# Cross-attention software pipeline: score matmuls of both token tiles issued together, with the per-step order of the PE, ScalarE, VectorE and GpSimd streams rearranged to match

A Trainium2 kernel in raw Bass, reviewed for correctness before it was run.

## The reference

~~~python
import numpy as np
import jax
import jax.numpy as jnp
def _softmax(x, axis=-1):
    return jax.nn.softmax(x, axis=axis)
def _gelu(x):
    return jax.nn.gelu(x, approximate=True)
def _silu(x):
    return jax.nn.silu(x)
def _sigmoid(x):
    return jax.nn.sigmoid(x)
def _layernorm(x, axis=-1, eps=1e-05):
    m = jnp.mean(x, axis=axis, keepdims=True)
    v = jnp.var(x, axis=axis, keepdims=True)
    return (x - m) / jnp.sqrt(v + eps)
def _scatter_add(tgt, idx, src, axis=0):
    return tgt.at[idx].add(src)
def _segment_sum(src, seg, n):
    return jax.ops.segment_sum(src, seg, n)
kernel_name = 'mk_xattn_ffn_d1_seqx_r8_98c636'
def setup_inputs(seed: int=0):
    np.random.seed(seed)
    _w = jnp.asarray
    def _rec_inputs():
        import jax
        import jax.numpy as jnp
        _rk = jax.random.key(seed)
        x = -0.000125 + 0.9999 * jax.random.normal(jax.random.fold_in(_rk, 1), (4, 256, 128), jnp.float32)
        _lenS = 256 - jax.random.randint(jax.random.fold_in(_rk, 7), (4,), 0, max(1, 256 // 4) + 1, jnp.int32)
        _lenS2 = 512 - jax.random.randint(jax.random.fold_in(_rk, 8), (4,), 0, max(1, 512 // 4) + 1, jnp.int32)
        _ctx_2048P = jax.random.normal(jax.random.fold_in(_rk, 11), (4, 16, 256), jnp.float32)
        _ctx_2048c = jax.random.dirichlet(jax.random.fold_in(_rk, 511), 0.3 * jnp.ones((16,), jnp.float32), (4, 512))
        _ctx_2048t = jnp.einsum('bsk,bkd->bsd', _ctx_2048c, _ctx_2048P)
        _ctx_2048t = _ctx_2048t * jax.lax.rsqrt(jnp.mean(jnp.square(_ctx_2048t)) + 1e-12) * 0.953939
        ctx_2048 = -1.39393e-06 + 0.999914 * (_ctx_2048t + 0.3 * jax.random.normal(jax.random.fold_in(_rk, 611), (4, 512, 256), jnp.float32))
        return (x, ctx_2048)
    x, ctx_2048 = _rec_inputs()
    def _L0_xattn_setup():
        import jax, jax.numpy as jnp
        import numpy as np
        B, N, DIM = (8, 512, 128)
        M, CTX = (32, 256)
        HEADS, DH = (16, 64)
        INNER = HEADS * DH
        EPS = 1e-06
        def _split_heads(t):
            b, n, _ = t.shape
            return t.reshape(b, n, HEADS, DH).transpose(0, 2, 1, 3)
        key = jax.random.key(seed)
        ks = jax.random.split(key, 6)
        x = jax.random.normal(ks[0], (B, N, DIM), dtype=jnp.float32)
        context = jax.random.normal(ks[1], (B, M, CTX), dtype=jnp.float32)
        Wq = jax.random.normal(ks[2], (DIM, INNER), dtype=jnp.float32) / np.sqrt(DIM)
        Wkv = jax.random.normal(ks[3], (CTX, 2 * INNER), dtype=jnp.float32) / np.sqrt(CTX)
        null_kv = jax.random.normal(ks[4], (2, DH), dtype=jnp.float32) / np.sqrt(2.0)
        Wout = jax.random.normal(ks[5], (INNER, DIM), dtype=jnp.float32) / np.sqrt(INNER)
        ln_scale = jnp.ones((DIM,), dtype=jnp.float32)
        ln_bias = jnp.zeros((DIM,), dtype=jnp.float32)
        return {'x': x, 'context': context, 'Wq': Wq, 'Wkv': Wkv, 'null_kv': null_kv, 'Wout': Wout, 'ln_scale': ln_scale, 'ln_bias': ln_bias}
    _L0_xattn_all = _L0_xattn_setup()
    _L0_xattn_in = {k: v for k, v in _L0_xattn_all.items() if k in ('Wq', 'Wkv', 'null_kv', 'Wout', 'ln_scale', 'ln_bias')}
    del _L0_xattn_all
    def _L0_ffn_setup():
        import jax, jax.numpy as jnp
        import numpy as np
        D = 128
        H = 16
        KV = 8
        HD = D // H
        M = 448
        E = 8
        TOPK = 2
        EPS = 1e-06
        ROPE_THETA = 10000.0
        def _rmsnorm(x, w, eps=EPS):
            xf = x.astype(jnp.float32)
            var = jnp.mean(xf * xf, axis=-1, keepdims=True)
            return (xf * jax.lax.rsqrt(var + eps)).astype(x.dtype) * w
        def _rope(q, k):
            S = q.shape[1]
            inv_freq = 1.0 / ROPE_THETA ** (jnp.arange(0, HD, 2, dtype=jnp.float32) / HD)
            ang = jnp.arange(S, dtype=jnp.float32)[:, None] * inv_freq[None, :]
            cos = jnp.concatenate([jnp.cos(ang), jnp.cos(ang)], axis=-1)[None, :, None, :]
            sin = jnp.concatenate([jnp.sin(ang), jnp.sin(ang)], axis=-1)[None, :, None, :]
            def rot_half(t):
                t1, t2 = jnp.split(t, 2, axis=-1)
                return jnp.concatenate([-t2, t1], axis=-1)
            return (q * cos + rot_half(q) * sin, k * cos + rot_half(k) * sin)
        key = jax.random.key(seed)
        ks = jax.random.split(key, 12)
        s = 0.02
        B, S = (2, 128)
        return {'x': jax.random.normal(ks[0], (B, S, D), jnp.float32), 'ln1_w': jnp.ones((D,), jnp.float32), 'ln2_w': jnp.ones((D,), jnp.float32), 'wq': jax.random.normal(ks[1], (D, H * HD), jnp.float32) * s, 'wk': jax.random.normal(ks[2], (D, KV * HD), jnp.float32) * s, 'wv': jax.random.normal(ks[3], (D, KV * HD), jnp.float32) * s, 'wo': jax.random.normal(ks[4], (H * HD, D), jnp.float32) * s, 'router_w': jax.random.normal(ks[5], (D, E), jnp.float32) * s, 'w_gate': jax.random.normal(ks[6], (E, D, M), jnp.float32) * s, 'w_up': jax.random.normal(ks[7], (E, D, M), jnp.float32) * s, 'w_down': jax.random.normal(ks[8], (E, M, D), jnp.float32) * s}
    _L0_ffn_all = _L0_ffn_setup()
    _L0_ffn_in = {k: v for k, v in _L0_ffn_all.items() if k in ('ln1_w', 'ln2_w', 'wq', 'wk', 'wv', 'wo', 'router_w', 'w_gate', 'w_up', 'w_down')}
    del _L0_ffn_all
    return {'x': x, 'ctx_2048': ctx_2048, 'L0_xattn_Wq': _L0_xattn_in['Wq'], 'L0_xattn_Wkv': _L0_xattn_in['Wkv'], 'L0_xattn_null_kv': _L0_xattn_in['null_kv'], 'L0_xattn_Wout': _L0_xattn_in['Wout'], 'L0_xattn_ln_scale': _L0_xattn_in['ln_scale'], 'L0_xattn_ln_bias': _L0_xattn_in['ln_bias'], 'L0_ffn_ln1_w': _L0_ffn_in['ln1_w'], 'L0_ffn_ln2_w': _L0_ffn_in['ln2_w'], 'L0_ffn_wq': _L0_ffn_in['wq'], 'L0_ffn_wk': _L0_ffn_in['wk'], 'L0_ffn_wv': _L0_ffn_in['wv'], 'L0_ffn_wo': _L0_ffn_in['wo'], 'L0_ffn_router_w': _L0_ffn_in['router_w'], 'L0_ffn_w_gate': _L0_ffn_in['w_gate'], 'L0_ffn_w_up': _L0_ffn_in['w_up'], 'L0_ffn_w_down': _L0_ffn_in['w_down']}
def reference(x, ctx_2048, L0_xattn_Wq, L0_xattn_Wkv, L0_xattn_null_kv, L0_xattn_Wout, L0_xattn_ln_scale, L0_xattn_ln_bias, L0_ffn_ln1_w, L0_ffn_ln2_w, L0_ffn_wq, L0_ffn_wk, L0_ffn_wv, L0_ffn_wo, L0_ffn_router_w, L0_ffn_w_gate, L0_ffn_w_up, L0_ffn_w_down):
    import jax
    import jax.numpy as jnp
    def _L0_xattn_ref(x, context, Wq, Wkv, null_kv, Wout, ln_scale, ln_bias):
        import jax, jax.numpy as jnp
        import numpy as np
        B, N, DIM = (8, 512, 128)
        M, CTX = (32, 256)
        HEADS, DH = (16, 64)
        INNER = HEADS * DH
        EPS = 1e-06
        def _split_heads(t):
            b, n, _ = t.shape
            return t.reshape(b, n, HEADS, DH).transpose(0, 2, 1, 3)
        scale = DH ** (-0.5)
        b = x.shape[0]
        q = _split_heads(jnp.einsum('bnd,df->bnf', x, Wq))
        kv = jnp.einsum('bmc,cf->bmf', context, Wkv)
        k, v = jnp.split(kv, 2, axis=-1)
        k, v = (_split_heads(k), _split_heads(v))
        nk = jnp.broadcast_to(null_kv[0], (b, HEADS, 1, DH))
        nv = jnp.broadcast_to(null_kv[1], (b, HEADS, 1, DH))
        k = jnp.concatenate((nk, k), axis=-2)
        v = jnp.concatenate((nv, v), axis=-2)
        q = q * scale
        sim = jnp.einsum('bhid,bhjd->bhij', q, k)
        attn = jax.nn.softmax(sim, axis=-1)
        out = jnp.einsum('bhij,bhjd->bhid', attn, v)
        out = out.transpose(0, 2, 1, 3).reshape(b, -1, INNER)
        out = jnp.einsum('bnf,fd->bnd', out, Wout)
        mu = jnp.mean(out, axis=-1, keepdims=True)
        var = jnp.var(out, axis=-1, keepdims=True)
        out = (out - mu) * jax.lax.rsqrt(var + EPS) * ln_scale + ln_bias
        return out
    def _L0_ffn_ref(x, ln1_w, ln2_w, wq, wk, wv, wo, router_w, w_gate, w_up, w_down):
        import jax, jax.numpy as jnp
        import numpy as np
        D = 128
        H = 16
        KV = 8
        HD = D // H
        M = 448
        E = 8
        TOPK = 2
        EPS = 1e-06
        ROPE_THETA = 10000.0
        def _rmsnorm(x, w, eps=EPS):
            xf = x.astype(jnp.float32)
            var = jnp.mean(xf * xf, axis=-1, keepdims=True)
            return (xf * jax.lax.rsqrt(var + eps)).astype(x.dtype) * w
        def _rope(q, k):
            S = q.shape[1]
            inv_freq = 1.0 / ROPE_THETA ** (jnp.arange(0, HD, 2, dtype=jnp.float32) / HD)
            ang = jnp.arange(S, dtype=jnp.float32)[:, None] * inv_freq[None, :]
            cos = jnp.concatenate([jnp.cos(ang), jnp.cos(ang)], axis=-1)[None, :, None, :]
            sin = jnp.concatenate([jnp.sin(ang), jnp.sin(ang)], axis=-1)[None, :, None, :]
            def rot_half(t):
                t1, t2 = jnp.split(t, 2, axis=-1)
                return jnp.concatenate([-t2, t1], axis=-1)
            return (q * cos + rot_half(q) * sin, k * cos + rot_half(k) * sin)
        B, S, _ = x.shape
        h = _rmsnorm(x, ln1_w)
        q = (h @ wq).reshape(B, S, H, HD)
        k = (h @ wk).reshape(B, S, KV, HD)
        v = (h @ wv).reshape(B, S, KV, HD)
        q, k = _rope(q, k)
        rep = H // KV
        k = jnp.repeat(k, rep, axis=2)
        v = jnp.repeat(v, rep, axis=2)
        scores = jnp.einsum('bqhd,bkhd->bhqk', q, k) / jnp.sqrt(jnp.float32(HD))
        causal = jnp.tril(jnp.ones((S, S), bool))
        scores = jnp.where(causal[None, None], scores, jnp.finfo(scores.dtype).min)
        attn = jax.nn.softmax(scores, axis=-1)
        ao = jnp.einsum('bhqk,bkhd->bqhd', attn, v).reshape(B, S, H * HD)
        x = x + ao @ wo
        h = _rmsnorm(x, ln2_w)
        logits = h @ router_w
        probs = jax.nn.softmax(logits, axis=-1)
        topv, topi = jax.lax.top_k(probs, TOPK)
        topv = topv / jnp.sum(topv, axis=-1, keepdims=True)
        weights = jnp.sum(jax.nn.one_hot(topi, E, dtype=h.dtype) * topv[..., None], axis=-2)
        gate = jnp.einsum('bsd,edm->bsem', h, w_gate)
        up = jnp.einsum('bsd,edm->bsem', h, w_up)
        act = jax.nn.silu(gate) * up * weights[..., None]
        moe = jnp.einsum('bsem,emd->bsd', act, w_down)
        return x + moe
    x = x + _L0_xattn_ref(_layernorm(x, axis=-1), ctx_2048, L0_xattn_Wq, L0_xattn_Wkv, L0_xattn_null_kv, L0_xattn_Wout, L0_xattn_ln_scale, L0_xattn_ln_bias)
    x = x + _L0_ffn_ref(_layernorm(x, axis=-1), L0_ffn_ln1_w, L0_ffn_ln2_w, L0_ffn_wq, L0_ffn_wk, L0_ffn_wv, L0_ffn_wo, L0_ffn_router_w, L0_ffn_w_gate, L0_ffn_w_up, L0_ffn_w_down)
    return x
_drawn_inputs = setup_inputs
def setup_inputs(seed=0):
    import zlib
    import numpy as np
    out = dict(_drawn_inputs(seed))
    spreads = {'L0_xattn_ln_scale': (1.0, 0.2),
     'L0_xattn_ln_bias': (0.0, 0.1),
     'L0_ffn_ln1_w': (1.0, 0.6),
     'L0_ffn_ln2_w': (1.0, 0.6)}
    factors = {'L0_xattn_null_kv': 8.0,
     'L0_ffn_wq': 8.0,
     'L0_ffn_wk': 8.0,
     'L0_ffn_wv': 3.926,
     'L0_ffn_wo': 3.835,
     'L0_ffn_router_w': 8.0,
     'L0_ffn_w_gate': 8.0,
     'L0_ffn_w_up': 8.0,
     'L0_ffn_w_down': 8.0}
    for name, (base, spread) in spreads.items():
        noise = np.random.default_rng([zlib.crc32(name.encode()), seed]).standard_normal(out[name].shape)
        drawn = base * np.exp(spread * noise) if base else spread * noise
        out[name] = jnp.asarray(drawn.astype(out[name].dtype))
    for name, factor in factors.items():
        out[name] = (out[name] * factor).astype(out[name].dtype)
    return out
~~~

## The kernel before

This version passed the check below.

Parts that the change does not touch are left out, as marked.

~~~python
from contextlib import ExitStack
import concourse.bass as bass
from concourse import mybir
F32 = mybir.dt.float32
F32R = mybir.dt.float32r
BF16 = mybir.dt.bfloat16
U32 = mybir.dt.uint32
ALU = mybir.AluOpType
ACT = mybir.ActivationFunctionType
AX_X = mybir.AxisListType.X
P = 128
BANK = 512
B, N, D = 4, 256, 128
TOK = B * N
TT = TOK // P
QT = N // P
M, C = 512, 256
KT = M // P
CT = C // P
H, DH = 16, 64
INNER = H * DH
X_SCALE = DH ** -0.5
PROJ = 5
FH, KV, HD = 16, 8, 8
REP = FH // KV
F_SCALE = float(HD) ** -0.5
E, HID = 8, 448
PAIRS = E // 2
SLABS = 2 * HID // P
CH = TOK // BANK
LN_EPS, RMS_EPS = 1e-5, 1e-6
MASKED = -1e30
# ... lines 33 to 46 left out
HP = H // 2
NP = B * HP
# ... lines 49 to 67 left out
FIRST = [("c", 0, 0), ("c", 1, 0), ("k", 0, 0), ("k", 1, 0), ("k", 2, 0),
         ("v", 0, 0), ("v", 0, 1), ("v", 0, 2), ("v", 0, 3), ("k", 3, 0)]
def first_heads(act, k, n, src):
# ... lines 71 to 74 left out
    elif kind == "k":
        last = act.activation(k.keys_hi[:, i, :], src[:, :], ACT.Copy)
    else:
        last = act.activation(values_of(k, i, t, 0), by_head(src[:, :]), ACT.Copy)
    last.then_inc(k.first_hi, 1)
def first_tails(dve, k, n, src):
# ... lines 81 to 84 left out
    elif kind == "k":
        last = dve.tensor_tensor(k.keys_lo[:, i, :], src[:, :], f(k.keys_hi[:, i, :]), ALU.subtract)
    else:
        last = dve.tensor_tensor(values_of(k, i, t, 1), by_head(src[:, :]), f(values_of(k, i, t, 0)), ALU.subtract)
    last.then_inc(k.first_lo, 1)
def load_and_split(nc, k, dram):
    with ExitStack() as ctx:
        def sb(name, shape, dt=F32):
            return ctx.enter_context(nc.sbuf_tensor(name, shape, dt))
        def sem(name):
            return ctx.enter_context(nc.semaphore(name))
# ... lines 96 to 108 left out
        pT = [ctx.enter_context(nc.psum_tensor(f"p_xnT{i}", [P, BANK], F32)) for i in range(2)]
        proj_bank = [ctx.enter_context(nc.psum_tensor(f"p_proj{i}", [P, BANK], F32)) for i in range(4)]
        pS0 = ctx.enter_context(nc.psum_tensor("p_s0", [P, TT, H], F32))
        pU = ctx.enter_context(nc.psum_tensor("p_u", [H, D], F32))
# ... lines 113 to 123 left out
        KEY_COLS, VALUE_COLS = slice(0, INNER), slice(INNER, 2 * INNER)
# ... lines 125 to 273 left out
def project_qkv(pe, k, b, out):
    pe.wait_ge(k.hT_lo_s, b + 1)
    for t in range(QT):
        cols = slice(t * P, (t + 1) * P)
        for m, (x, w) in enumerate(((k.hT_hi, k.wqkv_hi), (k.hT_lo, k.wqkv_hi), (k.hT_hi, k.wqkv_lo))):
            last = pe.matmul(out[:, t * N:(t + 1) * N], x[:, cols], w[:, :], start=m == 0, stop=m == 2)
    last.then_inc(k.qkv_ps, 1)
# ... lines 281 to 368 left out
def cross_attention(nc, k, dram):
    with ExitStack() as ctx:
        def sb(name, shape, dt=F32):
            return ctx.enter_context(nc.sbuf_tensor(name, shape, dt))
        def sem(name):
            return ctx.enter_context(nc.semaphore(name))
        def bank(name):
            return ctx.enter_context(nc.psum_tensor(name, [P, BANK], F32))
        O_KEPT = 6
        q_hi, q_lo = (sb(f"q_{s}", [P, 2, N], F32R) for s in ("hi", "lo"))
        neg_max, bias, d0, e0, row_sum, total, rinv = (
            sb(n, [P, QT, H]) for n in ("neg_max", "bias", "d0", "e0", "row_sum", "total", "rinv"))
# ... lines 381 to 392 left out
        bias_in, w_in, tables_in = sem("bias_in"), sem("w_in"), sem("tables_in")
        q_ps, q_hi_s, q_lo_s = sem("q_ps"), sem("q_hi_s"), sem("q_lo_s")
        s_ps, max_s, bias_s, d0_s = (sem(n) for n in ("s_ps", "max_s", "bias_s", "d0_s"))
        p_exp, e0_s, total_s, rinv_s, p0_s, p_norm_s = (
            sem(n) for n in ("p_exp", "e0_s", "total_s", "rinv_s", "p0_s", "p_norm_s"))
        t_ps, t_hi_s, t_lo_s = sem("t_ps"), sem("t_hi_s"), sem("t_lo_s")
        o_ps, o_raw_s, o_sum_s, o_hi_s, o_lo_s = sem("o_ps"), sem("o_raw_s"), sem("o_sum_s"), sem("o_hi_s"), sem("o_lo_s")
        p0_ps, p0_copied, p0_lo_s, y_ps, y_first = (
            sem(n) for n in ("p0_ps", "p0_copied", "p0_lo_s", "y_ps", "y_first"))
        c_ps, c_hi_s, c_lo_s = sem("c_ps"), sem("c_hi_s"), sem("c_lo_s")
        k_ps, k_hi_s, k_lo_s = sem("k_ps"), sem("k_hi_s"), sem("k_lo_s")
        v_ps, v_raw_s, v_hi_s, v_lo_s = sem("v_ps"), sem("v_raw_s"), sem("v_hi_s"), sem("v_lo_s")
        AHEAD = HP // 2
        QUART = 4
        STEPS = range(-2, NP + 3)
        def unit_at(g):
            n = g + AHEAD
            return n if g >= 0 and n < NP else None
        def context_at(g):
            return g // HP + 1 if g >= 0 and g % HP == AHEAD - 1 and g // HP + 1 < B else None
        def after_context(g):
            return g >= 1 and context_at(g - 1) is not None
# ... lines 415 to 424 left out
        def values_late(s):
            return after_context(s) or nulls_at(s) is not None or any(finishing(s, step) is not None for step in (Y_TURN, H_TURN, QKV))
        def score_bank(G, i):
            return s_bank[(2 * G + i) % 4]
        def rows(i):
            return slice(i * DH, (i + 1) * DH)
        def columns(g):
# ... lines 432 to 456 left out
        def _(pe):
            def project_q(g):
# ... lines 459 to 463 left out
                elif g >= 1:
                    pe.wait_ge(q_lo_s, g)
                for i, (w, x) in enumerate(((k.wq_hi, k.xnT_hi), (k.wq_hi, k.xnT_lo), (k.wq_lo, k.xnT_hi))):
                    last = pe.matmul(unit_bank[:, 0:N], w[:, columns(g), :].rearrange("p h d -> p (h d)"), x[:, b * N:(b + 1) * N],
                                     start=i == 0, stop=i == 2)
                last.then_inc(q_ps, 1)
            def keys_unit(g):
                n = unit_at(g)
                if n is None:
                    return
                pe.wait_ge(q_lo_s, g + 2)
                if n // HP >= 1:
                    pe.wait_ge(c_lo_s, n // HP * CT)
                project(pe, k, "k", n % HP, 0, unit_bank).then_inc(k_ps, 1)
            def values_unit(g):
                n = unit_at(g)
                if n is None:
                    return
                pe.wait_ge(k_lo_s, g + 1)
                project(pe, k, "v", n % HP // KT, n % KT, unit_bank).then_inc(v_ps, 1)
            def context_unit(g, i):
                b = context_at(g)
                if b is None:
                    return
                if i == 0:
                    pe.wait_ge(k.ctx_in, (b + 1) * 16)
                    pe.wait_ge(q_lo_s, g + 3)
                else:
                    pe.wait_ge(c_lo_s, (b - 1) * CT + 1)
                project(pe, k, "c", i, 0, unit_bank).then_inc(c_ps, 1)
            def scores(g, t):
                if not 0 <= g < NP:
                    return
                G = 2 * g + t
                if t == 0:
                    pe.wait_ge(q_lo_s, g + 1)
                    if g >= AHEAD:
                        pe.wait_ge(k_lo_s, g - AHEAD + 1)
                if G >= 2:
                    pe.wait_ge(p_exp, 2 * G - 2)
                for m, (q, keys) in enumerate(((q_hi, k.keys_hi), (q_lo, k.keys_hi), (q_hi, k.keys_lo))):
                    for i in range(2):
                        last = pe.matmul(score_bank(G, i)[:, :], q[rows(i), g % 2, t * P:(t + 1) * P], keys[rows(i), g % HP, :],
                                         start=m == 0, stop=m == 2)
                        if m == 2:
                            last.then_inc(s_ps, 1)
            def transpose_probs(g, i, half):
                if not 0 <= g < NP:
                    return
                n = 4 * g + 2 * i + half
                pe.wait_ge(p_norm_s, 4 * g + 2 + 2 * i)
                if n >= 2:
                    pe.wait_ge(t_lo_s, n - 1)
                for j in range(2):
                    for t in range(QT):
                        kt = 2 * half + j
                        last = pe.transpose(t_bank[half][:, j * N + t * P:j * N + (t + 1) * P],
                                            probs[:, g % 2, i, t, kt * P:(kt + 1) * P], k.ident[:, :])
                last.then_inc(t_ps, 1)
            def third_user_read(s):
                if nulls_at(s) is not None:
                    pe.wait_ge(p0_copied, nulls_at(s) + 1)
                if finishing(s, Y_TURN) is not None:
                    pe.wait_ge(k.y_tok_s, finishing(s, Y_TURN) + 1)
                if finishing(s, H_TURN) is not None:
                    pe.wait_ge(k.hT_s, finishing(s, H_TURN) + 1)
                if finishing(s, QKV) is not None:
                    pe.wait_ge(k.qkv_s, finishing(s, QKV) + 1)
            def weighted_values(g, i):
                if not 0 <= g < NP:
                    return
                pe.wait_ge(t_lo_s, 4 * g + 2 * i + 2)
                if i == 0 and g >= AHEAD and g % AHEAD == 0:
                    pe.wait_ge(v_lo_s, g)
                if 2 * g + i >= 1:
# ... lines 539 to 544 left out
                for kt in range(KT):
                    for n, x in enumerate((pT_hi, pT_lo)):
                        last = pe.matmul(o_part, k.vals[:, kt, 2 * (g % HP) + i, :], x[:, i, kt, :],
                                         start=kt == 0 and n == 0, stop=kt == KT - 1 and n == 1)
                last.then_inc(o_ps, 1)
            def project_out(s):
# ... lines 551 to 559 left out
                for j in range(QUART):
                    g = QUART * m + j
                    h = 2 * (g % HP)
                    for n, (w, x) in enumerate(((k.wout_hi, o_hi), (k.wout_hi, o_lo), (k.wout_lo, o_hi))):
                        last = pe.matmul(y_part, w[:, g % HP, :], x[:, g % O_KEPT, :], start=j == 0 and n == 0,
                                         stop=m % 2 == 0 and j == QUART - 1 and n == 2)
                if m % 2 == 1:
                    for n, (w, x) in enumerate(((k.u_hi, p0T_hi), (k.u_hi, p0T_lo), (k.u_lo, p0T_hi))):
                        last = pe.matmul(y_part, w[:, :], x[:, :], start=False, stop=n == 2)
                last.then_inc(y_ps, 1)
            def null_probs(s):
                b = nulls_at(s)
                if b is None:
                    return
                pe.wait_ge(p0_s, (b + 1) * HP * QT)
                pe.wait_ge(o_raw_s, min(2 * s, 2 * NP))
                for t in range(QT):
                    last = pe.transpose(out_bank[0:H, t * P:(t + 1) * P], p0[:, b * QT + t, :], k.ident[:, :])
                last.then_inc(p0_ps, 1)
            def finish_batch(s):
                if not any(finishing(s, step) is not None for step in (Y_TURN, H_TURN, QKV)):
                    return
                pe.wait_ge(o_raw_s, min(2 * s, 2 * NP))
                if s > NP:
                    third_user_read(s - 1)
                if finishing(s, Y_TURN) is not None:
                    turn_y(pe, k, finishing(s, Y_TURN), out_bank)
                if finishing(s, H_TURN) is not None:
                    turn_h(pe, k, finishing(s, H_TURN), y_part)
                if finishing(s, QKV) is not None:
                    project_qkv(pe, k, finishing(s, QKV), out_bank)
            for s in STEPS:
                transpose_probs(s - 1, 1, 1)
                if not after_context(s):
                    keys_unit(s)
                scores(s + 1, 1)
                transpose_probs(s, 0, 0)
                transpose_probs(s, 0, 1)
                project_out(s)
                if after_context(s):
                    keys_unit(s)
                if values_late(s):
                    weighted_values(s - 1, 1)
                    values_unit(s)
                else:
                    values_unit(s)
                    weighted_values(s - 1, 1)
                finish_batch(s)
                null_probs(s)
                transpose_probs(s, 1, 0)
                project_q(s + 2)
                weighted_values(s, 0)
                context_unit(s, 0)
                scores(s + 2, 0)
                context_unit(s, 1)
        @block.scalar
        def _(act):
            def q_head(g):
                if not 0 <= g < NP:
                    return
                act.wait_ge(q_ps, g + 1)
                if g >= 2:
                    act.wait_ge(s_ps, 4 * (g - 1))
                act.activation(q_hi[:, g % 2, :], unit_bank[:, 0:N], ACT.Copy).then_inc(q_hi_s, 1)
            def keys_head(g):
                n = unit_at(g)
                if n is None:
                    return
                act.wait_ge(k_ps, g + 1)
                act.activation(k.keys_hi[:, n % HP, :], unit_bank[:, :], ACT.Copy).then_inc(k_hi_s, 1)
            def values_copy(g):
                n = unit_at(g)
                if n is None:
                    return
                act.wait_ge(v_ps, g + 1)
                if g >= 2:
                    act.wait_ge(v_lo_s, g - 1)
                act.activation(v_raw[:, g % 2, :], unit_bank[:, :], ACT.Copy).then_inc(v_raw_s, 1)
            def context_head(g, i):
                b = context_at(g)
                if b is None:
# ... lines 641 to 643 left out
            def exponential(g, t, i):
                if not 0 <= g < NP:
                    return
                G = 2 * g + t
                h = 2 * (g % HP) + i
                act.wait_ge(bias_s, G + 1)
                if g >= 2:
                    act.wait_ge(t_ps, 4 * (g - 2) + 2 * i + 2)
                act.activation(probs[:, g % 2, i, t, :], score_bank(G, i)[:, :], ACT.Exp, bias=bias[:, t, h:h + 1], scale=X_SCALE,
                               accum_out=row_sum[:, t, h:h + 1]).then_inc(p_exp, 1)
            def null_exponential(g, t):
                if not 0 <= g < NP:
                    return
                act.wait_ge(d0_s, 2 * g + t + 1)
                act.activation(e0[:, t, columns(g)], d0[:, t, columns(g)], ACT.Exp).then_inc(e0_s, 1)
            def probs_head(g, i, half):
                if not 0 <= g < NP:
                    return
# ... lines 662 to 665 left out
                act.activation(pT_hi[:, i, 2 * half:2 * half + 2, :], t_bank[half][:, :].rearrange("p (j n) -> p j n", j=2),
                               ACT.Copy).then_inc(t_hi_s, 1)
            def o_copy(g, i):
                if not 0 <= g < NP:
                    return
# ... lines 671 to 675 left out
                b = nulls_at(s)
                if b is None:
                    return
                act.wait_ge(p0_ps, b + 1)
                if b >= 1:
                    act.wait_ge(p0_lo_s, b)
                act.activation(p0T[:, :], out_bank[0:H, 0:N], ACT.Copy).then_inc(p0_copied, 1)
            def finish_batch(s):
                if finishing(s, Y_TURN) is not None:
                    copy_y(act, k, finishing(s, Y_TURN), out_bank)
                if finishing(s, H_TURN) is not None:
                    copy_hT(act, k, finishing(s, H_TURN), y_part)
                if finishing(s, QKV) is not None:
                    copy_qkv(act, k, finishing(s, QKV), out_bank)
            def y_copy(s):
                m = projected_at(s)
                if m is None or m % 2 == 1:
                    return
                act.wait_ge(y_ps, m + 1)
                if m >= 4:
                    act.wait_ge(k.y_tok_ps, m // 2 - 1)
                act.activation(k.yT[:, m // 2 % 2, :], y_part, ACT.Copy).then_inc(y_first, 1)
            for s in STEPS:
                probs_head(s - 1, 1, 1)
                if not after_context(s):
                    keys_head(s)
                exponential(s + 1, 0, 0)
                probs_head(s, 0, 0)
                probs_head(s, 0, 1)
                exponential(s + 1, 0, 1)
                y_copy(s)
                if after_context(s):
                    keys_head(s)
                if values_late(s):
                    o_copy(s - 1, 1)
                    values_copy(s)
                else:
                    values_copy(s)
                    o_copy(s - 1, 1)
                null_head(s)
                finish_batch(s)
                null_exponential(s + 1, 0)
                q_head(s + 2)
                null_exponential(s + 1, 1)
                probs_head(s, 1, 0)
                exponential(s + 1, 1, 0)
                context_head(s, 0)
                exponential(s + 1, 1, 1)
                o_copy(s, 0)
                context_head(s, 1)
        @block.vector
        def _(dve):
            def q_tail(g):
                if not 0 <= g < NP:
                    return
                dve.wait_ge(q_hi_s, g + 1)
                if g >= 2:
                    dve.wait_ge(s_ps, 4 * (g - 1))
                dve.tensor_tensor(q_lo[:, g % 2, :], unit_bank[:, 0:N], f(q_hi[:, g % 2, :]), ALU.subtract).then_inc(q_lo_s, 1)
            def keys_tail(g):
                n = unit_at(g)
                if n is None:
                    return
                dve.wait_ge(k_hi_s, g + 1)
                dve.tensor_tensor(k.keys_lo[:, n % HP, :], unit_bank[:, :], f(k.keys_hi[:, n % HP, :]), ALU.subtract).then_inc(k_lo_s, 1)
            def context_tail(g, i):
                b = context_at(g)
                if b is None:
                    return
                dve.wait_ge(c_hi_s, (b - 1) * CT + i + 1)
                dve.tensor_tensor(k.cT_lo[:, i, :], unit_bank[:, :], f(k.cT_hi[:, i, :]), ALU.subtract).then_inc(c_lo_s, 1)
            def maximum(g, t, i):
                if not 0 <= g < NP:
                    return
                G = 2 * g + t
                h = 2 * (g % HP) + i
                dve.wait_ge(s_ps, 2 * G + i + 1)
                dve.tensor_reduce(neg_max[:, t, h:h + 1], score_bank(G, i)[:, :], AX_X, ALU.max, negate=True).then_inc(max_s, 1)
            def shift(g, t):
                if not 0 <= g < NP:
                    return
                G = 2 * g + t
                dve.wait_ge(max_s, 2 * G + 2)
                dve.scalar_tensor_tensor(bias[:, t, columns(g)], neg_max[:, t, columns(g)], X_SCALE,
                                         k.s0n[:, token_tile(G), columns(g)], ALU.mult, ALU.min).then_inc(bias_s, 1)
            def inverse_sum(g, t):
                if not 0 <= g < NP:
                    return
                dve.wait_ge(total_s, 2 * g + t + 1)
                dve.reciprocal(rinv[:, t, columns(g)], total[:, t, columns(g)]).then_inc(rinv_s, 1)
            def probs_tail(g, i, half):
                if not 0 <= g < NP:
                    return
# ... lines 769 to 774 left out
            def o_halves(g, i):
# ... lines 776 to 778 left out
                if g >= 2:
                    dve.wait_ge(o_lo_s, g - 1)
                dve.tensor_tensor(o_sum[rows(i), g % 2, :], o_raw[0:DH, g % 2, i, :], o_raw[DH:P, g % 2, i, :], ALU.add).then_inc(o_sum_s, 1)
            def finish_batch(s):
                if any(finishing(s, step) is not None for step in (Y_MOMENTS, ADD, MAKE_H, ROTATE)):
                    dve.wait_ge(o_sum_s, min(2 * s, 2 * NP))
                if finishing(s, Y_MOMENTS) is not None:
                    y_moments(dve, k, finishing(s, Y_MOMENTS))
                if finishing(s, ADD) is not None:
                    add_residual(dve, k, finishing(s, ADD))
                if finishing(s, MAKE_H) is not None:
                    make_h(dve, k, finishing(s, MAKE_H))
                if finishing(s, ROTATE) is not None:
                    rotate_queries(dve, k, finishing(s, ROTATE))
            def finish_early(s):
                if finishing(s, X1_MOMENTS) is not None:
                    dve.wait_ge(o_sum_s, min(2 * s - 2, 2 * NP))
                    x1_moments(dve, k, finishing(s, X1_MOMENTS))
            def y_add(s):
                m = projected_at(s)
                if m is None or m % 2 == 0:
                    return
                y = k.yT[:, m // 2 % 2, :]
                dve.wait_ge(y_ps, m + 1)
                dve.wait_ge(y_first, m // 2 + 1)
                dve.tensor_tensor(y, y_part, y, ALU.add).then_inc(k.y_whole, 1)
            for s in STEPS:
                probs_tail(s - 1, 1, 1)
                if not after_context(s):
                    keys_tail(s)
                maximum(s + 1, 1, 0)
                maximum(s + 1, 1, 1)
                probs_tail(s, 0, 0)
                shift(s + 1, 1)
                probs_tail(s, 0, 1)
                y_add(s)
                if after_context(s):
                    keys_tail(s)
                finish_early(s)
                o_halves(s - 1, 0)
                o_halves(s - 1, 1)
                q_tail(s + 2)
                inverse_sum(s + 1, 0)
                finish_batch(s)
                probs_tail(s, 1, 0)
                context_tail(s, 0)
                maximum(s + 2, 0, 0)
                inverse_sum(s + 1, 1)
                maximum(s + 2, 0, 1)
                shift(s + 2, 0)
                context_tail(s, 1)
        @block.gpsimd
        def _(pool):
            def null_gap(g, t):
                if not 0 <= g < NP:
                    return
                G = 2 * g + t
                pool.wait_ge(bias_s, G + 1)
                pool.tensor_tensor(d0[:, t, columns(g)], bias[:, t, columns(g)], k.s0n[:, token_tile(G), columns(g)], ALU.subtract)\
                    .then_inc(d0_s, 1)
            def whole_sum(g, t):
                if not 0 <= g < NP:
                    return
                G = 2 * g + t
                pool.wait_ge(p_exp, 2 * G + 2)
                pool.wait_ge(e0_s, G + 1)
                pool.tensor_tensor(total[:, t, columns(g)], row_sum[:, t, columns(g)], e0[:, t, columns(g)], ALU.add).then_inc(total_s, 1)
            def normalise(g, t, i):
                if not 0 <= g < NP:
                    return
                h = 2 * (g % HP) + i
                pool.wait_ge(rinv_s, 2 * g + t + 1)
                pool.tensor_scalar(probs[:, g % 2, i, t, :], probs[:, g % 2, i, t, :], rinv[:, t, h:h + 1], 1.0,
                                   ALU.mult, ALU.mult).then_inc(p_norm_s, 1)
            def null_weight(g, t):
                if not 0 <= g < NP:
                    return
                pool.tensor_tensor(p0[:, token_tile(2 * g + t), columns(g)], e0[:, t, columns(g)], rinv[:, t, columns(g)], ALU.mult)\
                    .then_inc(p0_s, 1)
            def values_split(g):
                n = unit_at(g)
                if n is None:
# ... lines 861 to 868 left out
                pool.tensor_tensor(values_of(k, i, t, 1), raw, f(values_of(k, i, t, 0)), ALU.subtract).then_inc(v_lo_s, 1)
            def o_split(g):
                if not 0 <= g < NP:
                    return
# ... lines 873 to 884 left out
                    pool.wait_ge(y_ps, 2 * b)
                linked(pool, k, pool.tensor_scalar(p0T_hi[:, :], p0T[:, :], 1.0, 1.0, ALU.mult, ALU.mult))
                pool.tensor_tensor(p0T_lo[:, :], p0T[:, :], f(p0T_hi[:, :]), ALU.subtract).then_inc(p0_lo_s, 1)
            def finish_batch(s):
                if finishing(s, Y_SCALE) is not None:
                    scale_y(pool, k, finishing(s, Y_SCALE))
                if finishing(s, X1_SCALE) is not None:
                    scale_x1(pool, k, finishing(s, X1_SCALE))
                if finishing(s, H_SCALE) is not None:
                    scale_h(pool, k, finishing(s, H_SCALE))
                if finishing(s, H_SPLIT) is not None:
                    split_hT(pool, k, finishing(s, H_SPLIT))
                if finishing(s, ROTATE) is not None:
                    rotate_keys(pool, k, finishing(s, ROTATE))
            pool.wait_ge(bias_in, 16)
            pool.tensor_tensor(k.x1[:, :, :], k.x1[:, :, :], over_tiles(k.bias_row), ALU.add).then_inc(k.x_bias_s, 1)
            pool.wait_ge(w_in, 4 * 16)
            linked(pool, k, pool.tensor_tensor(k.wqkv[:, :, :], k.wqkv[:, :, :],
                                               k.ln1_col[:, :].unsqueeze(2).broadcast_to([P, FH + 2 * KV, HD]), ALU.mult))
            wqkv = k.wqkv[:, :, :].rearrange("p h d -> p (h d)")
            linked(pool, k, pool.tensor_scalar(k.wqkv_hi[:, :], wqkv, 1.0, 1.0, ALU.mult, ALU.mult))
            pool.tensor_tensor(k.wqkv_lo[:, :], wqkv, f(k.wqkv_hi[:, :]), ALU.subtract)
            for s in STEPS:
                whole_sum(s, 1)
                normalise(s, 1, 0)
                normalise(s, 1, 1)
                normalise(s, 0, 1)
                null_gap(s + 1, 0)
                null_weight(s, 0)
                o_split(s - 2)
                null_weight(s, 1)
                null_split(s)
                finish_batch(s)
                whole_sum(s + 1, 0)
                null_gap(s + 1, 1)
                values_split(s)
                normalise(s + 1, 0, 0)
def stage_helpers(nc, ctx):
    def sb(name, shape, dt=F32):
        return ctx.enter_context(nc.sbuf_tensor(name, shape, dt))
    def sem(name):
        return ctx.enter_context(nc.semaphore(name))
    def bank(name, shape=(P, BANK)):
        return ctx.enter_context(nc.psum_tensor(name, list(shape), F32))
    return sb, sem, bank
def self_attention(nc, k, dram):
    with ExitStack() as ctx:
        sb, sem, bank = stage_helpers(nc, ctx)
        STACK = 4 * HD
        GROUPS = FH * STACK // P
        VW = 2 * HD + 1
        SA = B * KV
        q_quad = sb("q_quad", [P, 2, QT, FH, 4, HD], F32R)
        k_quad = sb("k_quad", [P, 2, QT, FH, 4, HD], F32R)
        v_all = sb("v_all", [P, TT, KV, VW], F32R)
        qT, kT = sb("qT_all", [P, GROUPS, TOK], F32R), sb("kT_all", [P, GROUPS, TOK], F32R)
        mask_f, mask = sb("mask_f", [P, 2 * P]), sb("mask", [P, 2 * P], BF16)
        ident_b = sb("ident_b", [P, P], BF16)
        k.late = sb("late_tokens", [P, 1, QT * (FH + 2 * KV) * HD])
        q_scaled = sb("q_scaled", [P, QT * FH, HD])
        neg_max = sb("neg_max4", [P, QT, FH])
# ... lines 946 to 948 left out
        HELD = 4
        LANE = P // HELD
        oT = sb("oT", [P, 2, REP * N])
        M_OUT = QT * REP * HELD
# ... lines 953 to 957 left out
        q_hi_s, q_quad_s, k_quad_s, f_ps, qT_s, kT_s, v_s = (
            sem(f"{n}4") for n in ("q_hi_s", "q_quad_s", "k_quad_s", "f_ps", "qT_s", "kT_s", "v_s"))
        s_ps, max_s, p_exp, a_ps, b_ps, a_hi_s, b_hi_s, a_lo_s, b_lo_s, o_ps, o_s, tok_ps, sum_s, ao_s = (
            sem(f"{n}4") for n in ("s_ps", "max_s", "p_exp", "a_ps", "b_ps", "a_hi_s", "b_hi_s", "a_lo_s", "b_lo_s", "o_ps", "o_s",
                                   "tok_ps", "sum_s", "ao_s"))
        block = ctx.enter_context(nc.Block())
        STEPS = range(-3, SA + 3)
        FEATURE_STEPS = (0, 1, 3, 4)
        LATE_BATCH = B - 1
        POST_STEPS = {-3: "y", 5: "h", 7: "qkv"}
# ... lines 968 to 1076 left out
        def _(pe):
# ... lines 1078 to 1098 left out
            def features(b, u, out):
# ... lines 1100 to 1107 left out
                last.then_inc(f_ps, 1)
            def scores(G):
                if not 0 <= G < SA:
                    return
# ... lines 1112 to 1117 left out
                if G >= 2:
                    pe.wait_ge(p_exp, G - 1)
                for j in range(REP):
                    r = STACK * ((REP * p + j) % 4)
# ... lines 1122 to 1125 left out
                for j in range(REP):
                    last = pe.matmul(diagonal(s_bank[(G % 2) * REP + j]), ident_b[:, :], mask[:, :], start=False, stop=True)
                last.then_inc(s_ps, 1)
            def transpose_keys0(G):
                if not 0 <= G < SA:
                    return
                out = free_bank("probs", G)
                pe.wait_ge(p_exp, G + 1)
                for j in range(REP):
                    for t in range(QT):
# ... lines 1136 to 1154 left out
            def weighted_values(G):
# ... lines 1156 to 1160 left out
                if G >= 1:
                    pe.wait_ge(o_s, G)
                for i, x in enumerate((pT_hi, pT_lo)):
                    pe.matmul(o_bank[0:VW, :], v_all[:, b * QT, p, :], x[:, G % 2, 0:KEYS0], start=i == 0, stop=False)
                for i, x in enumerate((pT_hi, pT_lo)):
                    last = pe.matmul(keys1(o_bank[0:VW, :]), v_all[:, b * QT + 1, p, :], x[:, G % 2, KEYS0:],
                                     start=False, stop=i == 1)
# ... lines 1168 to 1179 left out
            for s in STEPS:
# ... lines 1181 to 1186 left out
                weighted_values(s - 1)
                scores(s + 3)
        @block.scalar
        def _(act):
# ... lines 1191 to 1194 left out
            def exponentials(G):
# ... lines 1196 to 1200 left out
                for j in range(REP):
                    for t in range(QT):
                        n, h = (t + 1) * P, REP * (G % KV) + j
                        last = act.activation(p_raw[:, G % 4, j, t, 0:n], s_bank[(G % 2) * REP + j][:, t * N:t * N + n], ACT.Exp,
                                              bias=neg_max[:, t, h:h + 1])
                last.then_inc(p_exp, 1)
            def probs_head(G):
                if not 0 <= G < SA:
                    return
# ... lines 1210 to 1235 left out
            for s in STEPS:
                probs_head(s)
                extra(s)
                if s == -3:
# ... lines 1240 to 1247 left out
        def _(dve):
# ... lines 1249 to 1252 left out
            def maxima(G):
                if not 0 <= G < SA:
                    return
                dve.wait_ge(s_ps, G + 1)
                for t in range(QT):
                    last = dve.tensor_reduce(neg_max[:, t, REP * (G % KV):REP * (G % KV) + REP],
                                             s_pair[G % 2][:, :, t * N:t * N + (t + 1) * P], AX_X, ALU.max, negate=True)
                last.then_inc(max_s, 1)
            def probs_tail(G):
                if not 0 <= G < SA:
                    return
# ... lines 1264 to 1305 left out
            for s in STEPS:
# ... lines 1307 to 1310 left out
                maxima(s + 2)
                probs_tail(s)
                extra(s)
                probs_tail_1(s)
# ... lines 1315 to 1320 left out
def route(nc, k, dram):
    with ExitStack() as ctx:
# ... lines 1323 to 1397 left out
        def _(dve):
# ... lines 1399 to 1431 left out
            ids = k.iota[:, :].unsqueeze(1).broadcast_to([P, TT, E])
            for i, one in enumerate((pick, pick2)):
                last = dve.tensor_tensor(one[:, :, :], ids, wide(top_at_f[:, :, i]), ALU.is_equal)
            link(last)
            for i, one in enumerate((pick, pick2)):
                last = dve.tensor_tensor(one[:, :, :], one[:, :, :], wide(topn[:, :, i]), ALU.mult)
            link(last)
            link(dve.tensor_tensor(k.weights[:, :, :], pick[:, :, :], pick2[:, :, :], ALU.add))
def fetch_pair(sp, k, dram, g):
    if g >= 1:
        sp.wait_ge(k.split_s, g)
    for which, name in enumerate(("L0_ffn_w_gate", "L0_ffn_w_up")):
        sp.dma_start(k.gu_raw[:, which, :, :], dram[name][2 * g:2 * g + 2, :, :].rearrange("e d m -> d e m")).then_inc(k.raw_in, 16)
    rows = dram["L0_ffn_w_down"][2 * g:2 * g + 2, :, :].rearrange("e m d -> (e m) d")
    sp.dma_start(k.dn_raw[:, :, :], rows.rearrange("(s r) d -> r s d", r=P)).then_inc(k.raw_in, 16)
def split_pair(pool, k, g):
    pool.wait_ge(k.raw_in, (g + 1) * 48)
# ... lines 1449 to 1454 left out
def experts(nc, k, dram, out):
    with ExitStack() as ctx:
# ... lines 1457 to 1474 left out
        U = CH * SLABS
        ROWS = E * CH
        block = ctx.enter_context(nc.Block())
        MIXED, SPLIT = HID // P, HID % P
        PARTS = (slice(0, SPLIT), slice(SPLIT, P))
        UNITS = PAIRS * U
# ... lines 1481 to 1489 left out
        def _(pe):
# ... lines 1491 to 1498 left out
            def gate_up(n):
# ... lines 1500 to 1503 left out
                for which, out in ((0, g_bank[n % 3]), (1, u_bank[n % 3])):
                    for m, (w, x) in enumerate(((k.gu_hi, k.h2T_hi), (k.gu_hi, k.h2T_lo), (k.gu_lo, k.h2T_hi))):
                        last = pe.matmul(out[:, :], w[:, g, which, s * P:(s + 1) * P],
                                         x[:, c * BANK:(c + 1) * BANK], start=m == 0, stop=m == 2)
                last.then_inc(gu_ps, 1)
            def down(n):
                g, c, s = where(n)
                pe.wait_ge(a_lo_s, n + 1)
                for m, (w, x) in enumerate(((k.dn_hi, act_hi), (k.dn_hi, act_lo), (k.dn_lo, act_hi))):
                    last = pe.matmul(d_bank[c][:, :], w[:, g, s, :], x[:, n % 2, :], start=False, stop=False)
                last.then_inc(down_ps, 1)
# ... lines 1515 to 1604 left out
def build(nc, dram, out):
    k = Kernel()
    with ExitStack() as ctx:
        def sb(name, shape, dt=F32):
            return ctx.enter_context(nc.sbuf_tensor(name, shape, dt))
# ... lines 1610 to 1626 left out
        (k.y_whole, k.x_bias_s, k.y_tok_ps, k.y_tok_s, k.y_var, k.y_rstd, k.x1_s, k.x1_var, k.pool_step, k.dve_step,
         k.to_h_s, k.h_s, k.hT_ps, k.hT_s, k.hT_lo_s, k.qkv_ps, k.qkv_s, k.q_done, k.k_done) = (
            ctx.enter_context(nc.semaphore(n)) for n in (
                "y_whole", "x_bias_s", "y_tok_ps", "y_tok_s", "y_var", "y_rstd", "x1_s", "x1_var", "pool_step", "dve_step",
                "to_h_s", "h_s", "hT_ps", "hT_s", "hT_lo_s", "qkv_ps", "qkv_s", "q_done", "k_done"))
        with ExitStack() as own:
            def sw(name, shape, dt=F32R):
                return own.enter_context(nc.sbuf_tensor(name, shape, dt))
# ... lines 1635 to 1641 left out
            k.cT_hi, k.cT_lo = (sw(f"cT_{s}", [P, CT, M]) for s in ("hi", "lo"))
            k.keys_hi, k.keys_lo = (sw(f"keys_{s}", [P, HP, M]) for s in ("hi", "lo"))
            k.vals = sw("vals", [P, KT, H, 2 * DH])
            k.ctx_in, k.first_ps, k.first_hi, k.first_lo = (
                own.enter_context(nc.semaphore(n)) for n in ("ctx_in", "first_ps", "first_hi", "first_lo"))
# ... lines 1647 to 1653 left out
        k.raw_in, k.hi_made, k.split_s = (ctx.enter_context(nc.semaphore(n)) for n in ("raw_in", "hi_made", "split_s"))
        self_attention(nc, k, dram)
        k.d_bank = [ctx.enter_context(nc.psum_tensor(f"d_bank{c}", [P, BANK], F32)) for c in range(CH)]
# ... lines 1657 to 1672 left out
def kernel(**inputs):
# ... lines 1674 to 1678 left out
    dram = {name: nc.dram_tensor(f"in_{name}", a.shape, mybir.dt.from_np(a.dtype), kind="ExternalInput").ap()
            for name, a in arrays.items()}
    out = nc.dram_tensor("out", (B, N, D), F32, kind="ExternalOutput").ap()
# ... lines 1682 to 1685 left out
~~~

## The change

The change issues the score matmuls of both token tiles of a head pair in one place, `scores(g)`, one step ahead of use, instead of splitting them over two steps. The other engines' step bodies are rearranged around this. Maxima, shifts and exponentials run tile 0 then tile 1, normalisation follows in the same tile order, and small dependent operations move to where their inputs should already be ready. The aim is fewer stalls at the semaphores, with the arithmetic unchanged.

~~~diff
--- before.py
+++ after.py
@@ -490,24 +490,24 @@
                     pe.wait_ge(q_lo_s, g + 3)
                 else:
                     pe.wait_ge(c_lo_s, (b - 1) * CT + 1)
                 project(pe, k, "c", i, 0, unit_bank).then_inc(c_ps, 1)
-            def scores(g, t):
-                if not 0 <= g < NP:
-                    return
-                G = 2 * g + t
-                if t == 0:
-                    pe.wait_ge(q_lo_s, g + 1)
-                    if g >= AHEAD:
-                        pe.wait_ge(k_lo_s, g - AHEAD + 1)
-                if G >= 2:
-                    pe.wait_ge(p_exp, 2 * G - 2)
-                for m, (q, keys) in enumerate(((q_hi, k.keys_hi), (q_lo, k.keys_hi), (q_hi, k.keys_lo))):
-                    for i in range(2):
-                        last = pe.matmul(score_bank(G, i)[:, :], q[rows(i), g % 2, t * P:(t + 1) * P], keys[rows(i), g % HP, :],
-                                         start=m == 0, stop=m == 2)
-                        if m == 2:
-                            last.then_inc(s_ps, 1)
+            def scores(g):
+                if not 0 <= g < NP:
+                    return
+                pe.wait_ge(q_lo_s, g + 1)
+                if g >= AHEAD:
+                    pe.wait_ge(k_lo_s, g - AHEAD + 1)
+                for t in range(QT):
+                    G = 2 * g + t
+                    if G >= 2:
+                        pe.wait_ge(p_exp, 2 * G - 2)
+                    for m, (q, keys) in enumerate(((q_hi, k.keys_hi), (q_lo, k.keys_hi), (q_hi, k.keys_lo))):
+                        for i in range(2):
+                            last = pe.matmul(score_bank(G, i)[:, :], q[rows(i), g % 2, t * P:(t + 1) * P], keys[rows(i), g % HP, :],
+                                             start=m == 0, stop=m == 2)
+                            if m == 2:
+                                last.then_inc(s_ps, 1)
             def transpose_probs(g, i, half):
                 if not 0 <= g < NP:
                     return
                 n = 4 * g + 2 * i + half
@@ -591,9 +591,9 @@
             for s in STEPS:
                 transpose_probs(s - 1, 1, 1)
                 if not after_context(s):
                     keys_unit(s)
-                scores(s + 1, 1)
+                scores(s + 1)
                 transpose_probs(s, 0, 0)
                 transpose_probs(s, 0, 1)
                 project_out(s)
                 if after_context(s):
@@ -609,9 +609,8 @@
                 transpose_probs(s, 1, 0)
                 project_q(s + 2)
                 weighted_values(s, 0)
                 context_unit(s, 0)
-                scores(s + 2, 0)
                 context_unit(s, 1)
         @block.scalar
         def _(act):
             def q_head(g):
@@ -695,35 +694,35 @@
                 if m >= 4:
                     act.wait_ge(k.y_tok_ps, m // 2 - 1)
                 act.activation(k.yT[:, m // 2 % 2, :], y_part, ACT.Copy).then_inc(y_first, 1)
             for s in STEPS:
-                probs_head(s - 1, 1, 1)
                 if not after_context(s):
                     keys_head(s)
-                exponential(s + 1, 0, 0)
+                probs_head(s - 1, 1, 1)
+                o_copy(s - 1, 0)
                 probs_head(s, 0, 0)
                 probs_head(s, 0, 1)
-                exponential(s + 1, 0, 1)
                 y_copy(s)
                 if after_context(s):
                     keys_head(s)
+                exponential(s + 1, 0, 0)
                 if values_late(s):
                     o_copy(s - 1, 1)
                     values_copy(s)
                 else:
                     values_copy(s)
                     o_copy(s - 1, 1)
+                null_exponential(s + 1, 0)
+                exponential(s + 1, 0, 1)
                 null_head(s)
                 finish_batch(s)
-                null_exponential(s + 1, 0)
                 q_head(s + 2)
+                probs_head(s, 1, 0)
+                context_head(s, 0)
                 null_exponential(s + 1, 1)
-                probs_head(s, 1, 0)
                 exponential(s + 1, 1, 0)
-                context_head(s, 0)
+                context_head(s, 1)
                 exponential(s + 1, 1, 1)
-                o_copy(s, 0)
-                context_head(s, 1)
         @block.vector
         def _(dve):
             def q_tail(g):
                 if not 0 <= g < NP:
@@ -802,32 +801,32 @@
                 dve.wait_ge(y_ps, m + 1)
                 dve.wait_ge(y_first, m // 2 + 1)
                 dve.tensor_tensor(y, y_part, y, ALU.add).then_inc(k.y_whole, 1)
             for s in STEPS:
-                probs_tail(s - 1, 1, 1)
+                probs_tail(s - 1, 1, 0)
+                context_tail(s - 1, 1)
+                inverse_sum(s, 1)
                 if not after_context(s):
                     keys_tail(s)
-                maximum(s + 1, 1, 0)
-                maximum(s + 1, 1, 1)
+                probs_tail(s - 1, 1, 1)
+                maximum(s + 1, 0, 0)
+                maximum(s + 1, 0, 1)
+                shift(s + 1, 0)
                 probs_tail(s, 0, 0)
-                shift(s + 1, 1)
                 probs_tail(s, 0, 1)
                 y_add(s)
                 if after_context(s):
                     keys_tail(s)
+                maximum(s + 1, 1, 0)
+                maximum(s + 1, 1, 1)
+                shift(s + 1, 1)
                 finish_early(s)
                 o_halves(s - 1, 0)
+                inverse_sum(s + 1, 0)
+                q_tail(s + 2)
                 o_halves(s - 1, 1)
-                q_tail(s + 2)
-                inverse_sum(s + 1, 0)
                 finish_batch(s)
-                probs_tail(s, 1, 0)
                 context_tail(s, 0)
-                maximum(s + 2, 0, 0)
-                inverse_sum(s + 1, 1)
-                maximum(s + 2, 0, 1)
-                shift(s + 2, 0)
-                context_tail(s, 1)
         @block.gpsimd
         def _(pool):
             def null_gap(g, t):
                 if not 0 <= g < NP:
@@ -904,22 +903,22 @@
             wqkv = k.wqkv[:, :, :].rearrange("p h d -> p (h d)")
             linked(pool, k, pool.tensor_scalar(k.wqkv_hi[:, :], wqkv, 1.0, 1.0, ALU.mult, ALU.mult))
             pool.tensor_tensor(k.wqkv_lo[:, :], wqkv, f(k.wqkv_hi[:, :]), ALU.subtract)
             for s in STEPS:
+                o_split(s - 2)
                 whole_sum(s, 1)
                 normalise(s, 1, 0)
                 normalise(s, 1, 1)
-                normalise(s, 0, 1)
-                null_gap(s + 1, 0)
                 null_weight(s, 0)
-                o_split(s - 2)
                 null_weight(s, 1)
                 null_split(s)
                 finish_batch(s)
+                values_split(s - 1)
+                null_gap(s + 1, 0)
+                null_gap(s + 1, 1)
                 whole_sum(s + 1, 0)
-                null_gap(s + 1, 1)
-                values_split(s)
                 normalise(s + 1, 0, 0)
+                normalise(s + 1, 0, 1)
 def stage_helpers(nc, ctx):
     def sb(name, shape, dt=F32):
         return ctx.enter_context(nc.sbuf_tensor(name, shape, dt))
     def sem(name):
~~~

## The check

The check is the build for the chip, then a run in the instruction-level simulator with its race detector on. The run must end, and the outputs must be finite and agree with the reference within bounds. The ways it can end:

A. it passes
B. a data race: two accesses to the same memory (SBUF, PSUM or DRAM) that nothing orders, a PSUM bank conflict among them
C. a semaphore race: a wait that different increments can meet, or an increment or clear that is not ordered with a wait and can change what the wait sees
D. deadlock or hang: instructions wait on each other for ever, whether the build finds the cycle, the simulator stops, or the run times out
E. NaN or inf turns up in an output or on the way
F. wrong values: finite, but they differ from the reference by more than the check allows
G. a read of memory that was never written or still holds another tile's data, or an access out of bounds
H. the build refuses the kernel: no space, an operand or instruction that the hardware rules do not allow, or a check of the builder such as low-precision accumulation
I. the chip stops the program with an error

## The review, before the run

**Normalised probabilities (`probs`), highest risk.** GpSimd writes this buffer in `normalise(g, t, i)`. PE reads it in `transpose_probs(g, i, half)`, and `p_norm_s` orders the two.

- The reader is unchanged: `pe.wait_ge(p_norm_s, 4 * g + 2 + 2 * i)`. It then transposes `probs[:, g % 2, i, t, ...]` for both `t in range(QT)`.
- Old order of (t, i) for one g: (0,0) at the end of step g-1, then (1,0), (1,1), (0,1). Count 4g+2 therefore meant that both tiles of head i=0 were normalised.
- New order: `normalise(s + 1, 0, 0)` and `normalise(s + 1, 0, 1)` end step s. `normalise(s, 1, 0)` and `normalise(s, 1, 1)` follow in the next step. Count 4g+2 now means tile 0 of both heads. Tile 1 of head 0 is only done at 4g+3.

With g=0, PE needs `p_norm_s >= 2`, which (0,0) and (0,1) satisfy in pool step -1. It may then read `probs[:, 0, 0, 1, :]` while `normalise(0, 1, 0)` still has to read and rewrite it in place.

Other edges that might close this gap:

- `scores(s + 1)` waits for `p_exp` 4s+4. That orders the raw exponential before the transpose, but not the normalisation.
- The `t_lo_s` waits before `transpose_probs(s, 0, *)` are 4s-1 and 4s. They reach VectorE's `probs_tail(s - 1, 1, *)`. At best that puts `inverse_sum(s, 1)` before the second transpose, and nothing returns from GpSimd.
- `q_lo_s` and `k_lo_s` say nothing about GpSimd's `normalise(s, 1, 0)`.

The Trainium skill's big-picture page says engines run independently and synchronise only through semaphores, so these two accesses are unordered. Head 1 is safe, because 4g+4 covers all four normalisations.

**Does the run reach this point?** Step -1:

- `scores(0)` needs `q_lo_s` 1, which comes from step -2.
- VectorE makes maxima and shifts for both tiles, so `bias_s` reaches 2.
- GpSimd runs both `null_gap` calls.
- ScalarE runs `exponential(0,0,0)`, `null_exponential(0,0)` and `exponential(0,0,1)`.
- `whole_sum(0,0)`, `inverse_sum(0,0)` and two normalisations follow.
- `q_head(1)` and `q_tail(1)` give `q_lo_s` 2, and tile 1's exponentials bring `p_exp` to 4.

In step 0 `scores(1)` needs exactly `q_lo_s` 2 and `p_exp` 2 and 4. PE therefore arrives at the doubtful transpose with no earlier block.

**Null-key step, second risk.**

- ScalarE now runs `null_exponential(s + 1, 0)`, which waits for `d0_s`, before `null_head(s)`.
- GpSimd now runs `null_gap(s + 1, 0)`, which feeds `d0_s`, after `null_split(s)`.
- `null_split` reads `p0T`, which `null_head` writes. Its wait is in omitted lines.
- If it waits for the same step's `p0_copied`, ScalarE and GpSimd wait on each other at the first batch's null step. The old order had both pairs the other way round.
- `p0_s` must reach 16 there, so this is seven or more steps after the probability conflict.

**Checked and found safe.**

- Score banks: `(2G+i) % 4` repeats at G+2, and `wait_ge(p_exp, 2G-2)` covers both exponentials of G-2. Exponential order is still (0,0), (0,1), (1,0), (1,1).
- `s_ps`: two increments per G, and `maximum` waits for `2G+i+1`.
- `bias`, `d0`, `e0`, `rinv`: columns repeat only after eight pairs.
- `unit_bank`: the key, value, query and context order on PE is kept. `context_tail(s - 1, 1)` still runs before the `keys_tail` that follows it.
- `values_split(s - 1)`: `values_copy(s)` needs `v_lo_s` s-1, made in pool step s-1. `weighted_values(s, 0)` needs s, made in pool step s.
- `o_copy(s - 1, 0)` still precedes `o_copy(s - 1, 1)`, so the `o_raw_s` counts hold.
- `probs` reuse: `exponential` still waits for `t_ps` of g-2.
- Shapes, dtypes and allocations do not change.

**Least trusted place:** the `p_norm_s` threshold in `transpose_probs` against the new `normalise` order. If undetected it would also mix unnormalised weights into the output, but a race detector should object first.

A 2%, B 76%, C 1%, D 16%, E 0.5%, F 3%, G 0.5%, H 0.5%, I 0.5%.

Forecast: B

## The result

The version failed with a data race.

~~~text
RaceCondition: Single-core race (core 0)
WRITE(attn_probs) without proper synchronization with prior op READ(attn_probs) which is PE instruction #118, but this WRITE is only synchronized with PE instructions through #98.
Prior Instruction I-360 :  PE Matmult out=[dt.float32@bank4_set+128:[[512, 128], [1, 128]]] in=[dt.float32@ident_set:[[128, 128], [1, 128]], dt.float32@attn_probs_set+512:[[4096, 128], [1, 128]]] start_tensor_calc=True stop_tensor_calc=True is_transpose=True tile_size=(128, 128) tile_position=(0, 0) 
Current Instruction I-5775 :  PL TensorScalarPtr wait:S[rinv_s]>=2 out=[dt.float32@attn_probs_set+512:[[4096, 128], [1, 512]]] in=[dt.float32@attn_probs_set+512:[[4096, 128], [1, 512]], dt.float32@rinv_set+16:[[32, 128], [1, 1]], 1] op0=AluOpType.mult reverse0=False op1=AluOpType.mult reverse1=False apply_transpose=False is_tensor_scalar_addr=False is_scalar_tensor_tensor=False is_tensor_tensor_scan=False negate_second_output=False  update:S[p_norm_s]++1
~~~

## The repair

A later version passed the same check. Against the failing version:

~~~diff
--- before.py
+++ after.py
@@ -505,19 +505,19 @@
                         for i in range(2):
                             last = pe.matmul(score_bank(G, i)[:, :], q[rows(i), g % 2, t * P:(t + 1) * P], keys[rows(i), g % HP, :],
                                              start=m == 0, stop=m == 2)
                             if m == 2:
                                 last.then_inc(s_ps, 1)
             def transpose_probs(g, i, half):
                 if not 0 <= g < NP:
                     return
                 n = 4 * g + 2 * i + half
-                pe.wait_ge(p_norm_s, 4 * g + 2 + 2 * i)
+                pe.wait_ge(p_norm_s, 4 * g + 3 + i)
                 if n >= 2:
                     pe.wait_ge(t_lo_s, n - 1)
                 for j in range(2):
                     for t in range(QT):
                         kt = 2 * half + j
                         last = pe.transpose(t_bank[half][:, j * N + t * P:j * N + (t + 1) * P],
                                             probs[:, g % 2, i, t, kt * P:(kt + 1) * P], k.ident[:, :])
                 last.then_inc(t_ps, 1)
             def third_user_read(s):
~~~

## Why

**The fault.** `p_norm_s` is one counter that serves all four normalisations of a head pair. What a threshold on it covers therefore depends on the order in which GpSimd issues them. The change reordered the increments and left the threshold in `transpose_probs` as it was: `pe.wait_ge(p_norm_s, 4 * g + 2 + 2 * i)`.

For one `g`, written as (t, i), the order and the count reached are:

- Before: (0,0)=4g+1, (1,0)=4g+2, (1,1)=4g+3, (0,1)=4g+4. Count 4g+2 means both token tiles of head 0.
- After: (0,0)=4g+1, (0,1)=4g+2, (1,0)=4g+3, (1,1)=4g+4. Count 4g+2 means tile 0 of both heads.

For `i == 0`, PE then reads both tiles through `for t in range(QT)`. Tile 1 of head 0 may still be waiting for its in-place multiply. For `i == 1` the threshold is 4g+4, which covers everything in either order.

**The message, decoded.** The GpSimd instruction has `wait:S[rinv_s]>=2`. `normalise` waits for `2 * g + t + 1`, so g=0 and t=1.

Its scalar is at `rinv_set+16`. Offsets count elements and each tile has 16 heads, so this is t=1, h=0, hence i=0. Its output `attn_probs_set+512` with a run of 512 is `probs[:, 0, 0, 1, :]`. The instruction is `normalise(0, 1, 0)`.

The PE instruction reads 128 columns from the same +512 and writes column 128 of its bank. That is `transpose_probs(0, 0, 0)` with j=0, t=1, kt=0.

**Order of events.**

1. In pool step -1, `normalise(0, 0, 0)` and `normalise(0, 0, 1)` bring `p_norm_s` to 2.
2. In PE step 0 the wait for 2 is met. For g=0, half 0, `n` is 0, so there is no `t_lo_s` wait. The transpose reads tile 1.
3. In pool step 0, `normalise(0, 1, 0)` writes tile 1. Its only wait is on `rinv_s`.

The write's chain back to PE runs through `rinv_s`, `total_s` and `p_exp` to PE work before the transpose. The message says it reaches #98, while the read is #118. Nothing orders the pair in either direction.

The intended order is write, then read. The tool names the read as the prior operation, so in this run the transpose took tile 1 before it was normalised.

**The repair.** One line changes: `pe.wait_ge(p_norm_s, 4 * g + 3 + i)`. For i=0 it waits for 4g+3, the first count that includes (1,0). For i=1 it is still 4g+4. This cures the fault: the missing edge from the multiply to the transpose now exists for every `g`, and the later version passed the same check.

**What has nothing to do with it.** The merged `scores(g)`, the moved exponentials, maxima, shifts and `o_copy`, the later `values_split(s - 1)` and the order of `null_head` against `null_exponential` all remain in the passing version. Restoring the old `normalise` order would also make the old threshold true again, but that is not run and would give up part of the reordering.

**Not settled.** The detector reported one pair. That the same gap recurs for later `g` follows from the code but is not run. No run shows how far the outputs would have been off with the detector silent.

## On a chip

Yes, it could do harm: the Trainium skill's big-picture page says engines run in parallel and synchronise only through semaphores, so PE could transpose head 0's tile 1 while it is raw or partly scaled, giving wrong attention weights with no wait to prevent it. How often it would happen depends on timing, and no chip run is shown.

## The review in hindsight

The forecast was right, and so was the cause. The deciding step was to write out the increments of `p_norm_s` in both orders and ask what count 4g+2 stands for: "Count 4g+2 now means tile 0 of both heads. Tile 1 of head 0 is only done at 4g+3." The instruction pair it named, `normalise(0, 1, 0)` against the transpose of `probs[:, 0, 0, 1, :]`, is the pair in the message, and 4g+3 is the threshold the repair uses for head 0.

Two further steps made it firm. It followed the other waits in front of the transpose (`p_exp`, `t_lo_s`, `q_lo_s`, `k_lo_s`) and found none that came back from GpSimd's multiply. It also walked step -1 to show that PE reaches the transpose without an earlier block.

The second suspicion, a deadlock between `null_head` and `null_split`, was stated as conditional on a wait in omitted lines and placed later in the run. The repaired version keeps that order and its run ends, so the deadlock does not occur.

## What to carry to other kernels

When one semaphore counts several different operations, list the increments in their new order after any reordering of the producer, and write down for each waiter's threshold which operations it now covers. A total that is unchanged over the step proves nothing about the intermediate counts. Check each waiter against everything it reads: here the wait needed both tiles of one head, but the reordered count gave one tile of both heads. Waits in the middle of a group are the first to recompute. A wait at the group's last count needs the check too, because an increment of the next group may have moved ahead of one of this group.
